# A change to a kernel

A Trainium2 kernel in raw Bass. Each change is traced through the code before it is run; then its result is given, and at the end why.

## The inputs

The reference program's inputs, by name, type and shape:

~~~text
L0_attn_hidden_states: float32 [4, 512, 256]
L0_attn_norm1_w: float32 [256]
L0_attn_in_proj_w: float32 [256, 1288]
L0_attn_conv_w: float32 [768, 4]
L0_attn_conv_b: float32 [768]
L0_attn_dt_bias: float32 [8]
L0_attn_A_log: float32 [8]
L0_attn_D_param: float32 [8]
L0_attn_mixer_norm_w: float32 [512]
L0_attn_out_proj_w: float32 [512, 256]
L0_attn_norm2_w: float32 [256]
L0_attn_gate_w: float32 [256, 704]
L0_attn_up_w: float32 [256, 704]
L0_attn_down_w: float32 [704, 256]
L0_ffn_gate_w: float32 [256, 8]
L0_ffn_w1: float32 [8, 256, 896]
L0_ffn_w2: float32 [8, 896, 256]
L0_ffn_w3: float32 [8, 256, 896]
~~~

## The kernel

This version passes the check below. Parts that the changes do not touch are left out, as marked.

~~~python
from contextlib import ExitStack
import numpy as np
import concourse.bass as bass
from concourse import mybir
P = 128
SEQS, SEQ = 4, 512
TOKENS = SEQS * SEQ
CH = SEQ // P
D = 256
KD = D // P
INNER = 512
HEADS, HD = 8, 64
STATE = 128
CONV = INNER + 2 * STATE
CB = CONV // P
TAPS = 4
PROJ = 2 * INNER + 2 * STATE + HEADS
INTER = 704
JB = -(-INTER // P)
E, TOP = 8, 2
M = 896
MB = M // P
HALF = M // 2
TILES = TOKENS * TOP // P + E - 1
LIST = TOKENS // P
SLOT_TILES = E * LIST + TILES - E - LIST + 1
EXPERT = 2 * KD * M + MB * D
EARLY = 2
LN_EPS, RMS_EPS = 1e-5, 1e-6
SERIES = 8
F32 = mybir.dt.float32
I32 = mybir.dt.int32
ALU = mybir.AluOpType
ACT = mybir.ActivationFunctionType
AX = mybir.AxisListType.X
C_ID, C_UPTO, C_AFTER, C_BEFORE, C_ONES = 0, P, 2 * P, 3 * P, 4 * P
C_RANK = 5 * P
C_LISTS = C_RANK + E
C_FULL = C_LISTS + E
C_TILE = C_FULL + LIST
C_ROW = C_TILE + TILES
C_TOKEN = C_ROW + 1
C_POW = C_TOKEN + SEQS * CH
N_CONST = C_POW + 4
V_N1, V_MN, V_N2 = 0, KD, KD + 4
V_CW = V_N2 + KD
V_CB = V_CW + CB * TAPS
V_DTB = V_CB + CB
V_ALOG = V_DTB + HEADS
V_D = V_ALOG + HEADS
N_VEC = V_D + HEADS
# ... lines 52 to 69 left out
class Steps:
    def __init__(self, eng, sem, length):
        self.eng, self.sem, self.length = eng, sem, length
    def start(self, n):
        self.n, self.k = n, 0
    def then(self, ins):
        self.k += 1
        assert self.k <= self.length
        ins.then_inc(self.sem, 1)
        self.eng.wait_ge(self.sem, self.n * self.length + self.k)
    def end(self):
        assert self.k == self.length, (self.k, self.length)
def nth(n, per, k):
    return n * per + (k + 1)
def build(nc, hidden, vecs, consts, empty, in_proj, out_proj, gate_w, up_w, down_w,
          router_w, w1, w2, w3, out):
    xn_rows = nc.dram_tensor("xn_rows", [TOKENS + P, D], F32).ap()
    lists = nc.dram_tensor("lists", [SLOT_TILES * P, 2], F32).ap()
    ctx = ExitStack()
    with ctx:
        def sem(name):
            return ctx.enter_context(nc.semaphore(name))
        COLS = 53200
        big = ctx.enter_context(nc.sbuf_tensor("big", [P, COLS], F32))
        at = [EARLY * EXPERT]
        def cols(*shape):
            n = int(np.prod(shape))
            a = at[0]
            at[0] += n
            assert at[0] <= COLS, at[0]
            v = big[:, a:a + n]
            if len(shape) == 2:
                v = v.rearrange("p (a b) -> p a b", b=shape[1])
            if len(shape) == 3:
                v = v.rearrange("p (a b c) -> p a b c", b=shape[1], c=shape[2])
            return v
# ... lines 106 to 115 left out
        xs = cols(INNER)
        xdt = cols(2, INNER)
        xdtd = cols(2, INNER)
        xsd = cols(2, INNER)
# ... lines 120 to 127 left out
        h1 = cols(CH, D)
        h2T = cols(KD, SEQ)
        sg = cols(2, SEQ)
        hid = cols(JB, SEQ)
        xn = cols(CH, D)
# ... lines 133 to 154 left out
        vec = cols(N_VEC)
        wr = cols(KD, E)
        aneg = cols(HEADS)
        zero = cols(D)
        lg, rd, re_, rp, req, rsc, o1, o2, rq, sel, rpos, radr, rt = (cols(CH, E) for _ in range(13))
# ... lines 160 to 186 left out
        def expert_cols(e, off, n):
            return big[:, bass.ds(e * EXPERT + off, n)]
        ps = ctx.enter_context(nc.psum_tensor("ps", [P, 8 * 512], F32))
        def bank(k, n=1):
            return ps[:, k * 512:(k + n) * 512]
        small_in, win_in, wout_in, wout_scaled, rest_in, x_first, x_rest = map(sem, ("small_in", "win_in", "wout_in", "wout_scaled", "rest_in", "x_first", "x_rest"))
        early_in, expert_in, lists_in, zeroed, pads_out = map(sem, ("early_in", "expert_in", "lists_in", "zeroed", "pads_out"))
        aneg_exp, aneg_ready, run_zero = map(sem, ("aneg_exp", "aneg_ready", "run_zero"))
        ln1_var, ln1_r, h_ready, hT_ps, hT0_taken, hT1_taken = map(sem, ("ln1_var", "ln1_r", "h_ready", "hT_ps", "hT0_taken", "hT1_taken"))
        cur_kept = sem("cur_kept")
        dt_ps, dt_taken, dt_abs, dt_exp, dA_ready, dec_ps, dec_taken = map(sem, ("dt_ps", "dt_taken", "dt_abs", "dt_exp", "dA_ready", "dec_ps", "dec_taken"))
        xbc_ps, tap_done, conv_taken, xc_ready = map(sem, ("xbc_ps", "tap_done", "conv_taken", "xc_ready"))
        z_ps, z_taken = map(sem, ("z_ps", "z_taken"))
        xs_ps, xs_taken, bg_ps, bg_taken, seg_ps, seg_taken = map(sem, ("xs_ps", "xs_taken", "bg_ps", "bg_taken", "seg_ps", "seg_taken"))
        mda_ready, xdt_ready, xdtd_ready, xsd_ready, em_ready = map(sem, ("mda_ready", "xdt_ready", "xdtd_ready", "xsd_ready", "em_ready"))
        y_ps, y_taken, s_ps, s_taken, y3_ready, y4_ready, ssy_ready, ry_ready = map(sem, ("y_ps", "y_taken", "s_ps", "s_taken", "y3_ready", "y4_ready", "ssy_ready", "ry_ready"))
        yT_ps, yT_taken, o_ps, o_taken, xh_ready, ssh_ready, rh_ready = map(sem, ("yT_ps", "yT_taken", "o_ps", "o_taken", "xh_ready", "ssh_ready", "rh_ready"))
        h2_ready, h2T_ps, h2T0_taken, h2T1_taken = map(sem, ("h2_ready", "h2T_ps", "h2T0_taken", "h2T1_taken"))
        gate_ps, gate_taken, up_ps, up_taken, down_ps, down_taken = map(sem, ("gate_ps", "gate_taken", "up_ps", "up_taken", "down_ps", "down_taken"))
        ln2_var, ln2_r, xn_ready, xn_out, x1_out = map(sem, ("ln2_var", "ln2_r", "xn_ready", "xn_out", "x1_out"))
        xnT_ps, xnT_taken, lg_ps, lg_taken = map(sem, ("xnT_ps", "xnT_taken", "lg_ps", "lg_taken"))
        route_d, route_e, sel_ready, pos_ps, pos_taken, rec_ready, rec_out = map(sem, ("route_d", "route_e", "sel_ready", "pos_ps", "pos_taken", "rec_ready", "rec_out"))
        ridx_ready, erow_ready, recg_in, recT_ps, ids_ready = map(sem, ("ridx_ready", "erow_ready", "recg_in", "recT_ps", "ids_ready"))
        gidx_ready, sidx_ready, xg_in, xT_ps, xT_taken = map(sem, ("gidx_ready", "sidx_ready", "xg_in", "xT_ps", "xT_taken"))
        a_ps, a_taken, b_ps, b_taken, eT_ps, eT0_taken, eT1_taken, yd_ps, yd_taken, y_added = map(sem, ("a_ps", "a_taken", "b_ps", "b_taken", "eT_ps", "eT0_taken", "eT1_taken", "yd_ps", "yd_taken", "y_added"))
        ln1_step, dt_step, conv_step, gm_step, y_step, s_step, a_step, ln2_step, route_step, table_step = map(sem, ("ln1_step", "dt_step", "conv_step", "gm_step", "y_step", "s_step", "a_step", "ln2_step", "route_step", "table_step"))
        pool_ln1, pool_ry, pool_rh = map(sem, ("pool_ln1", "pool_ry", "pool_rh"))
        def over_seqs(eng, body):
            body(0, False, True)
            with eng.Fori(1, SEQS - 1) as b:
                body(b, True, True)
            body(SEQS - 1, True, False)
        block = ctx.enter_context(nc.Block())
        @block.sync
        def _(sp):
            xv = hidden.rearrange("(t p) d -> p t d", p=P)
            sp.dma_start(x[:, 0:CH, :], xv[:, 0:CH, :]).then_inc(x_first, 16)
            sp.dma_start(cst, consts).then_inc(small_in, 16)
            sp.dma_start(vec, vecs).then_inc(small_in, 16)
            sp.dma_start(win, in_proj.rearrange("(k p) n -> p k n", p=P)).then_inc(win_in, 16)
            sp.dma_start(wout, out_proj.rearrange("(k p) n -> p k n", p=P)).then_inc(wout_in, 16)
            sp.dma_start(x[:, CH:, :], xv[:, CH:, :]).then_inc(x_rest, 16)
            sp.dma_start(wgate, gate_w.rearrange("(k p) n -> p k n", p=P)).then_inc(rest_in, 16)
            sp.dma_start(wup, up_w.rearrange("(k p) n -> p k n", p=P)).then_inc(rest_in, 16)
            sp.dma_start(wdown[:, 0:JB - 1, :], down_w[0:(JB - 1) * P, :].rearrange("(k p) n -> p k n", p=P)).then_inc(rest_in, 16)
            sp.dma_start(wdown[0:INTER - (JB - 1) * P, JB - 1, :], down_w[(JB - 1) * P:INTER, :]).then_inc(rest_in, 16)
            sp.dma_start(wr, router_w.rearrange("(k p) n -> p k n", p=P)).then_inc(rest_in, 16)
            sp.dma_start(lists, empty).then_inc(lists_in, 16)
            sp.wait_ge(zeroed, 1)
            sp.dma_start(xn_rows[TOKENS:, :], zero).then_inc(pads_out, 16)
            sp.dma_start(out[TOKENS:, :], zero).then_inc(pads_out, 16)
            def load_expert(e, done):
                a = e * EXPERT
                for w, off in ((w1, 0), (w3, KD * M)):
                    sp.dma_start(big[:, a + off:a + off + KD * M].rearrange("p (k n) -> p k n", k=KD),
                                 w[e].rearrange("(k p) n -> p k n", p=P)).then_inc(done, 16)
                sp.dma_start(big[:, a + 2 * KD * M:a + EXPERT].rearrange("p (k n) -> p k n", k=MB),
                             w2[e].rearrange("(k p) n -> p k n", p=P)).then_inc(done, 16)
            for e in range(EARLY):
                load_expert(e, early_in)
            x1_rows = out[0:TOKENS, :].rearrange("(t p) d -> p t d", p=P)
            xn_tiles = xn_rows[0:TOKENS, :].rearrange("(t p) d -> p t d", p=P)
            def body(b, prev, nxt):
                sp.wait_ge(down_taken, nth(b, CH, CH - 1))
                sp.dma_start(x1_rows[:, bass.ds(b * CH, CH), :], x[:, bass.ds(b * CH, CH), :]).then_inc(x1_out, 16)
                sp.wait_ge(xn_ready, nth(b, 1, 0))
                sp.dma_start(xn_tiles[:, bass.ds(b * CH, CH), :], xn).then_inc(xn_out, 16)
            over_seqs(sp, body)
            sp.wait_ge(x1_out, 16 * SEQS)
            sp.wait_ge(xn_out, 16 * SEQS)
            sp.wait_ge(lg_ps, SEQS * CH)
            for e in range(EARLY, E):
                if e > EARLY:
                    sp.wait_ge(expert_in, 48 * (e - EARLY))
                load_expert(e, expert_in)
            sp.wait_ge(pads_out, 32)
            sp.wait_ge(lists_in, 16)
        @block.tensor
        def _(pe):
            mm = nc.tensor.matmul
            def transposed(out_ap, in_ap, n=P):
                return nc.tensor.transpose(out_ap, in_ap, ident[0:n, 0:n])
            def hT_(n):
                pe.wait_ge(h_ready, nth(n, 1, 0))
                for k in range(KD):
                    for t in range(CH):
                        last = transposed(bank(2 + k)[:, t * P:(t + 1) * P], h[:, t, k * P:(k + 1) * P])
                    last.then_inc(hT_ps, 1)
            def dt_(n):
                pe.wait_ge(hT0_taken, nth(n, 1, 0))
                pe.wait_ge(hT1_taken, nth(n, 1, 0))
                for t in range(CH):
                    for k in range(KD):
                        last = mm(bank(1)[:, t * HEADS:(t + 1) * HEADS], hT[:, k, t * P:(t + 1) * P],
                                  win[:, k, PROJ - HEADS:PROJ], start=(k == 0), stop=(k == KD - 1))
                last.then_inc(dt_ps, 1)
            def dec_(n):
                pe.wait_ge(dA_ready, nth(n, 1, 0))
                for i, tri in enumerate((tri_after, tri_upto, ones)):
                    last = mm(bank(1)[:, i * CH * HEADS:(i + 1) * CH * HEADS], tri,
                              dA.rearrange("p a b -> p (a b)"), start=True, stop=True)
                last.then_inc(dec_ps, 1)
            def xbc_(n, j):
                if j >= 2:
                    pe.wait_ge(conv_taken, nth(n, CB, j - 2))
                for k in range(KD):
                    last = mm(bank(4 + j % 2), win[:, k, INNER + j * P:INNER + (j + 1) * P], hT[:, k, :],
                              start=(k == 0), stop=(k == KD - 1))
                last.then_inc(xbc_ps, 1)
            def z_(b, t):
                if t >= 2:
                    pe.wait_ge(z_taken, nth(b, CH, t - 2))
                elif t == 1:
                    pe.wait_ge(dec_taken, nth(b, 1, 0))
                for k in range(KD):
                    last = mm(bank(t % 2), hT[:, k, t * P:(t + 1) * P], win[:, k, 0:INNER],
                              start=(k == 0), stop=(k == KD - 1))
                last.then_inc(z_ps, 1)
            def front(b, c, prev):
                l = slice(c * P, (c + 1) * P)
                if c == 0:
                    pe.wait_ge(xc_ready, nth(b, CB, CB - 1))
                    if prev:
                        pe.wait_ge(gate_taken, b * JB)
                        pe.wait_ge(up_taken, b * JB)
                else:
                    pe.wait_ge(xs_taken, nth(b, CH, c - 1))
                    if prev and c >= 2:
                        pe.wait_ge(lg_taken, nth(b - 1, CH, c - 2))
                for j in range(4):
                    last = transposed(bank(2)[:, j * P:(j + 1) * P], xc[:, j, l])
                last.then_inc(xs_ps, 1)
                if c > 0:
                    pe.wait_ge(bg_taken, nth(b, CH, c - 1))
                transposed(bank(3)[:, 0:P], xc[:, 4, l])
                mm(bank(3)[:, P:2 * P], xc[:, 4, l], xc[:, 5, l], start=True, stop=True).then_inc(bg_ps, 1)
                pe.wait_ge(mda_ready, nth(b, CH, c))
                if c > 0:
                    pe.wait_ge(seg_taken, nth(b, CH, c - 1))
                elif prev:
                    pe.wait_ge(down_taken, b * CH)
                for i in range(2):
                    last = mm(bank(4 + i), tri_after, mda[:, c % 2, i * 512:(i + 1) * 512], start=True, stop=True)
                last.then_inc(seg_ps, 1)
            def back(b, c, prev):
# ... lines 332 to 340 left out
                pe.wait_ge(em_ready, nth(b, CH, c))
                pe.wait_ge(xdt_ready, nth(b, CH, c))
                for hh in range(HEADS):
                    last = mm(bank(6)[:, hh * HD:(hh + 1) * HD], em[:, c % 2, hh * P:(hh + 1) * P],
                              xdt[:, c % 2, hh * HD:(hh + 1) * HD], start=True, stop=True)
                last.then_inc(y_ps, 1)
                if c < CH - 1:
                    pe.wait_ge(xdtd_ready, nth(b, CH - 1, c))
                    if c == 0 and not prev:
                        pe.wait_ge(z_taken, CH)
                    mm(bank(1), bg[:, c % 2, 0:P], xdtd[:, c % 2, :], start=True, stop=True).then_inc(s_ps, 1)
            def yT_(b, c):
                pe.wait_ge(y4_ready, nth(b, CH, c))
                if c > 0:
                    pe.wait_ge(o_taken, nth(b, CH, c - 1))
                for j in range(4):
                    last = transposed(bank(0)[:, j * P:(j + 1) * P], yb[:, c % 2, j * P:(j + 1) * P])
                last.then_inc(yT_ps, 1)
            def out_(b, c):
                pe.wait_ge(yT_taken, nth(b, CH, c))
                if isinstance(b, int) and b == 0 and c == 0:
                    pe.wait_ge(wout_scaled, 1)
                for k in range(4):
                    last = mm(bank(0)[:, 0:D], yTs[:, k, :], wout[:, k, :], start=(k == 0), stop=(k == 3))
                last.then_inc(o_ps, 1)
            def xnT_(n, t, b=None):
                pe.wait_ge(xn_ready, nth(n, 1, 0))
                if b is not None and t < CH - 1:
                    pe.wait_ge(xs_taken, nth(b, CH, t + 1))
                elif t > 0:
                    pe.wait_ge(lg_taken, nth(n, CH, t - 1))
                for k in range(KD):
                    last = transposed(bank(2)[:, k * P:(k + 1) * P], xn[:, t, k * P:(k + 1) * P])
                last.then_inc(xnT_ps, 1)
            def logits(n, t):
                pe.wait_ge(xnT_taken, nth(n, CH, t))
                for k in range(KD):
                    last = mm(bank(2)[:, D:D + E], xnT[:, k, :], wr[:, k, :], start=(k == 0), stop=(k == KD - 1))
                last.then_inc(lg_ps, 1)
            def positions(n):
                pe.wait_ge(sel_ready, nth(n, 1, 0))
                s = sel.rearrange("p a b -> p (a b)")
                mm(bank(6)[:, 0:CH * E], tri_before, s, start=True, stop=True)
                mm(bank(6)[:, CH * E:2 * CH * E], ones, s, start=True, stop=True).then_inc(pos_ps, 1)
            def mlp_up(b, j, nxt):
                w = min(P, INTER - j * P)
                bk = 2 * (j % 2)
                if j == 0:
                    pe.wait_ge(h2T0_taken, nth(b, 1, 0))
                    pe.wait_ge(h2T1_taken, nth(b, 1, 0))
                    pe.wait_ge(o_taken, nth(b, CH, CH - 1))
                    if nxt:
                        pe.wait_ge(z_taken, nth(b + 1, CH, CH - 1))
# ... lines 394 to 403 left out
            def mlp_down(b, t):
                if t == 0:
                    pe.wait_ge(up_taken, nth(b, JB, JB - 1))
                if t >= 2:
                    pe.wait_ge(down_taken, nth(b, CH, t - 2))
                for j in range(JB):
                    w = min(P, INTER - j * P)
                    last = mm(bank(4 + t % 2)[:, 0:D], hid[0:w, j, t * P:(t + 1) * P], wdown[0:w, j, :],
                              start=(j == 0), stop=(j == JB - 1))
                last.then_inc(down_ps, 1)
# ... lines 414 to 427 left out
            def body(b, prev, nxt):
# ... lines 429 to 441 left out
                if prev:
                    pe.wait_ge(lg_taken, b * CH)
                if nxt:
                    pe.wait_ge(bg_taken, nth(b, CH, CH - 1))
# ... lines 446 to 454 left out
                if nxt:
                    pe.wait_ge(dt_taken, nth(b, 1, 1))
                    dec_(b + 1)
                    pe.wait_ge(o_taken, nth(b, CH, CH - 1))
                    z_(b + 1, 0)
                    z_(b + 1, 1)
# ... lines 461 to 475 left out
                    pe.wait_ge(bg_taken, nth(b, CH, CH - 1))
                    pe.wait_ge(seg_taken, nth(b, CH, CH - 1))
                for j in range(JB):
                    mlp_up(b, j, nxt)
                    if prev and j == 3:
                        positions(b - 1)
                if nxt:
                    pe.wait_ge(conv_taken, nth(b + 1, CB, CB - 1))
                for t in range(CH):
                    mlp_down(b, t)
            over_seqs(pe, body)
            pe.wait_ge(gate_taken, SEQS * JB)
            for t in range(CH):
                xnT_(SEQS - 1, t)
                logits(SEQS - 1, t)
            pe.wait_ge(pos_taken, SEQS - 1)
            positions(SEQS - 1)
            pe.wait_ge(recg_in, 16)
            for i in range(2):
                last = transposed(bank(7)[:, i * TILES:(i + 1) * TILES],
                                  recg[0:TILES, :].rearrange("t (s two) -> t two s", two=2)[:, i, :], TILES)
            last.then_inc(recT_ps, 1)
            pe.wait_ge(erow_ready, 1)
            pe.wait_ge(ids_ready, 1)
            pe.wait_ge(early_in, 48 * EARLY)
            def xT_(i):
                pe.wait_ge(xg_in, 16 * (i + 1))
                for k in range(KD):
                    last = transposed(bank(6)[:, k * P:(k + 1) * P], xg[:, k * P:(k + 1) * P])
                last.then_inc(xT_ps, 1)
            def up(e, off, bk, done):
                for k in range(KD):
                    for n in range(2):
                        last = mm(bank(bk + n)[:, 0:HALF], xT[:, k, :], expert_cols(e, off + k * M + n * HALF, HALF),
                                  start=(k == 0), stop=(k == KD - 1))
                last.then_inc(done, 1)
            def hT_turn(i):
                pe.wait_ge(b_taken, i + 1)
                for j in range(MB):
                    last = transposed(bank(4, 2)[:, j * P:(j + 1) * P], ha[:, j, :])
                last.then_inc(eT_ps, 1)
            def down(i, first=False):
                e = pe.value_load(erow[0:1, bass.ds(i, 1)], min_val=0, max_val=E - 1)
                pe.wait_ge(eT0_taken, i + 1)
                pe.wait_ge(eT1_taken, i + 1)
                if not first:
                    pe.wait_ge(yd_taken, i)
                for j in range(MB):
                    last = mm(bank(7)[:, 0:D], hTs[:, j, :], expert_cols(e, 2 * KD * M + j * D, D),
                              start=(j == 0), stop=(j == MB - 1))
                last.then_inc(yd_ps, 1)
# ... lines 527 to 551 left out
        def _(act):
            A = nc.scalar.activation
            act.wait_ge(small_in, 32)
            A(aneg, vec[:, V_ALOG:V_ALOG + HEADS], ACT.Exp).then_inc(aneg_exp, 1)
            def hT0(n):
                act.wait_ge(hT_ps, nth(n, 2, 0))
                A(hT[:, 0, :], bank(2), ACT.Copy, scale=vec[:, V_N1:V_N1 + 1]).then_inc(hT0_taken, 1)
            def dt_e(n):
                act.wait_ge(dt_abs, nth(n, 1, 0))
                A(dtu, dta, ACT.Exp, scale=-1.0).then_inc(dt_exp, 1)
            def dec_e(n):
                act.wait_ge(dec_ps, nth(n, 1, 0))
                A(dec.rearrange("p a b c -> p (a b c)"), bank(1)[:, 0:3 * CH * HEADS], ACT.Exp).then_inc(dec_taken, 1)
            def tap(n, j):
                act.wait_ge(xbc_ps, nth(n, CB, j))
                w = V_CW + j * TAPS + TAPS - 1
                A(xc[:, j, :], bank(4 + j % 2), ACT.Identity, scale=vec[:, w:w + 1],
                  bias=vec[:, V_CB + j:V_CB + j + 1]).then_inc(tap_done, 1)
            def conv_silu(n, j):
                act.wait_ge(conv_taken, nth(n, CB, j))
                A(xc[:, j, :], xc[:, j, :], ACT.Silu).then_inc(xc_ready, 1)
            def front(b, c):
                act.wait_ge(xs_ps, nth(b, CH, c))
                if not (isinstance(b, int) and b == 0 and c == 0):
                    act.wait_ge(xsd_ready, b * CH + c)
                A(xs, bank(2), ACT.Copy).then_inc(xs_taken, 1)
                act.wait_ge(bg_ps, nth(b, CH, c))
                A(bg[:, c % 2, :], bank(3)[:, 0:2 * P], ACT.Copy).then_inc(bg_taken, 1)
                act.wait_ge(seg_ps, nth(b, CH, c))
                A(em[:, c % 2, :], bank(4, 2), ACT.Exp).then_inc(seg_taken, 1)
            def z_silu(b, t):
                act.wait_ge(z_ps, nth(b, CH, t))
                A(sz[:, t, :], bank(t % 2), ACT.Silu).then_inc(z_taken, 1)
            def yT_copy(b, c):
                act.wait_ge(yT_ps, nth(b, CH, c))
                A(yTs.rearrange("p a b -> p (a b)"), bank(0), ACT.Copy).then_inc(yT_taken, 1)
            def xnT_copy(n, t):
                act.wait_ge(xnT_ps, nth(n, CH, t))
                A(xnT.rearrange("p k n -> p (k n)"), bank(2)[:, 0:D], ACT.Copy).then_inc(xnT_taken, 1)
            def square_y(b, c):
                act.wait_ge(y4_ready, nth(b, CH, c))
                A(junk_y, yb[:, c % 2, :], ACT.Square, accum_out=ssy[:, c:c + 1]).then_inc(ssy_ready, 1)
            def square_h(b, c):
                act.wait_ge(o_taken, nth(b, CH, c))
                if not (isinstance(b, int) and b == 0 and c == 0):
                    act.wait_ge(ssh_ready, b * CH + c)
                A(junk_h, h1[:, c, :], ACT.Square, accum_out=ssh[:, c:c + 1]).then_inc(ssh_ready, 1)
            def route_exp(n):
                act.wait_ge(route_d, nth(n, 1, 0))
                A(re_, rd, ACT.Exp).then_inc(route_e, 1)
            hT0(0)
# ... lines 603 to 613 left out
            def body(b, prev, nxt):
# ... lines 615 to 638 left out
                if nxt:
# ... lines 640 to 647 left out
                    z_silu(b + 1, 3)
                act.wait_ge(h2T_ps, nth(b, 2, 0))
                A(h2T[:, 0, :], bank(6), ACT.Copy, scale=vec[:, V_N2:V_N2 + 1]).then_inc(h2T0_taken, 1)
                if nxt:
                    conv_silu(b + 1, 2)
                    tap(b + 1, 4)
                    conv_silu(b + 1, 3)
                    tap(b + 1, 5)
                for j in range(JB):
                    w = min(P, INTER - j * P)
                    if nxt and j < 2:
                        conv_silu(b + 1, 4 + j)
                    act.wait_ge(gate_ps, nth(b, JB, j))
                    if j >= 2:
                        act.wait_ge(up_taken, nth(b, JB, j - 2))
                    A(sg[0:w, j % 2, :], bank(2 * (j % 2))[0:w, :], ACT.Silu).then_inc(gate_taken, 1)
            over_seqs(act, body)
            for t in range(CH):
                xnT_copy(SEQS - 1, t)
            route_exp(SEQS - 1)
            def xT_copy(i):
                act.wait_ge(xT_ps, i + 1)
                A(xT.rearrange("p k n -> p (k n)"), bank(6)[:, 0:D], ACT.Copy).then_inc(xT_taken, 1)
            def turn_tail(i):
                act.wait_ge(eT_ps, i + 1)
                A(hTs[:, 4:MB, :].rearrange("p a b -> p (a b)"), bank(5)[:, 0:(MB - 4) * P], ACT.Copy).then_inc(eT1_taken, 1)
            def tile(i, prev, nxt):
                act.wait_ge(a_ps, i + 1)
                if prev:
                    act.wait_ge(b_taken, i)
                A(sa, bank(0, 2).rearrange("p (a b) -> p a b", a=2)[:, :, 0:HALF], ACT.Silu).then_inc(a_taken, 1)
                if prev:
                    turn_tail(i - 1)
                if nxt:
                    xT_copy(i + 1)
# ... lines 683 to 689 left out
        def _(v):
            V = nc.vector
            idle = cols(8)
            def pass_wait(k):
                V.memset(idle[:, k:k + 1], 0.0)
# ... lines 695 to 712 left out
            def ln1_h(n):
                v.wait_ge(ln1_r, nth(n, 1, 0))
                for t in range(CH):
                    last = V.tensor_scalar(h[:, t, :], x[:, bass.ds(n * CH + t, 1), :].rearrange("p a d -> p (a d)"),
                                           mv[:, t, 0:1], rr[:, t:t + 1], ALU.subtract, ALU.mult)
                last.then_inc(h_ready, 1)
            def hT1(n):
                v.wait_ge(hT_ps, nth(n, 2, 1))
                V.tensor_scalar(hT[:, 1, :], bank(3), vec[:, V_N1 + 1:V_N1 + 2], None, ALU.mult).then_inc(hT1_taken, 1)
            def dt_abs_(n):
                v.wait_ge(dt_ps, nth(n, 1, 0))
                V.tensor_tensor(dtx, bank(1)[:, 0:CH * HEADS].rearrange("p (a b) -> p a b", b=HEADS),
                                vec[:, V_DTB:V_DTB + HEADS].unsqueeze(1).to_broadcast([P, CH, HEADS]), ALU.add).then_inc(dt_taken, 1)
                v.wait_ge(dt_taken, nth(n, 1, 0))
                V.scalar_tensor_tensor(dta, dtx, -1.0, dtx, ALU.mult, ALU.max).then_inc(dt_abs, 1)
            def dt_softplus(n):
# ... lines 729 to 742 left out
                dts_.end()
                V.tensor_tensor(dA, dtv, aneg.unsqueeze(1).to_broadcast([P, CH, HEADS]), ALU.mult).then_inc(dA_ready, 1)
            def conv_taps(n, j):
                conv.start(n * CB + j)
                v.wait_ge(tap_done, nth(n, CB, j))
                for s in range(1, TAPS):
                    w = V_CW + j * TAPS + TAPS - 1 - s
                    last = V.scalar_tensor_tensor(xc[:, j, s:SEQ], bank(4 + j % 2)[:, 0:SEQ - s], vec[:, w:w + 1],
                                                  xc[:, j, s:SEQ], ALU.mult, ALU.add)
                    if s < TAPS - 1:
                        conv.then(last)
                conv.end()
                last.then_inc(conv_taken, 1)
            def heads(a):
                return a.rearrange("p (h q) -> p h q", h=HEADS)
            def over_head(a, n=HD):
                return a.unsqueeze(2).to_broadcast([P, HEADS, n])
            def front(b, c):
                v.wait_ge(bg_taken, nth(b, CH, c))
                V.tensor_tensor(gm[:, c % 2, :], bg[:, c % 2, P:2 * P], tri_upto, ALU.mult).then_inc(gm_step, 1)
                v.wait_ge(gm_step, nth(b, CH, c))
                v.wait_ge(seg_taken, nth(b, CH, c))
                V.tensor_tensor(heads(em[:, c % 2, :]), heads(em[:, c % 2, :]),
                                gm[:, c % 2, :].unsqueeze(1).to_broadcast([P, HEADS, P]), ALU.mult).then_inc(em_ready, 1)
            def y_(b, c):
                v.wait_ge(y_ps, nth(b, CH, c))
                if c == 0:
                    V.tensor_copy(yb[:, 0, :], bank(6)).then_inc(y_taken, 1)
                else:
                    V.tensor_tensor(heads(yb[:, c % 2, :]), heads(bank(7)), over_head(dec[:, 1, c, :]), ALU.mult).then_inc(y_step, 1)
                    v.wait_ge(y_step, nth(b, CH - 1, c - 1))
                    V.tensor_tensor(yb[:, c % 2, :], yb[:, c % 2, :], bank(6), ALU.add).then_inc(y_taken, 1)
            def state(b, c):
                if c == 0:
                    v.wait_ge(s_ps, nth(b, CH - 1, c))
                    V.tensor_copy(st, bank(1)).then_inc(s_taken, 1)
                elif c < CH - 1:
                    V.tensor_tensor(heads(st), heads(st), over_head(dec[:, 2, c, :]), ALU.mult).then_inc(s_step, 1)
                    v.wait_ge(s_step, nth(b, CH - 2, c - 1))
                    v.wait_ge(s_ps, nth(b, CH - 1, c))
                    V.tensor_tensor(st, st, bank(1), ALU.add).then_inc(s_taken, 1)
            def decayed_x(b, c):
                v.wait_ge(xdt_ready, nth(b, CH, c))
                if c == 0:
                    v.wait_ge(dec_taken, nth(b, 1, 0))
                V.tensor_tensor(heads(xdtd[:, c % 2, :]), heads(xdt[:, c % 2, :]), over_head(dec[:, 0, c, :]), ALU.mult).then_inc(xdtd_ready, 1)
            def h1_(b, c):
                V.tensor_scalar(ab, x[:, bass.ds(b * CH + c, 1), :].rearrange("p a d -> p (a d)"),
                                cur_mv[:, c, 0:1], cur_rs[:, c:c + 1], ALU.subtract, ALU.mult).then_inc(a_step, 1)
                v.wait_ge(a_step, nth(b, CH, c))
                v.wait_ge(o_ps, nth(b, CH, c))
                v.wait_ge(ry_ready, nth(b, CH, c))
                V.scalar_tensor_tensor(h1[:, c, :], bank(0)[:, 0:D], ry[:, c:c + 1], ab, ALU.mult, ALU.add).then_inc(o_taken, 1)
            def logits(n, t):
                v.wait_ge(lg_ps, nth(n, CH, t))
                V.tensor_copy(lg[:, t, :], bank(2)[:, D:D + E]).then_inc(lg_taken, 1)
            def xn_(n):
                v.wait_ge(ln2_r, nth(n, 1, 0))
                if not (isinstance(n, int) and n == 0):
                    v.wait_ge(xn_out, 16 * n)
                for t in range(CH):
                    last = V.tensor_scalar(xn[:, t, :], x[:, bass.ds(n * CH + t, 1), :].rearrange("p a d -> p (a d)"),
                                           mv2[:, t, 0:1], rs2[:, t:t + 1], ALU.subtract, ALU.mult)
                last.then_inc(xn_ready, 1)
            def over_e(a):
                return a.unsqueeze(2).to_broadcast([P, CH, E])
            def over_t(a):
                return a.unsqueeze(1).to_broadcast([P, CH, E])
            def route_max(n):
                rt_.start(n)
                v.wait_ge(lg_taken, nth(n, CH, CH - 1))
                rt_.then(V.tensor_reduce(rmx, lg, AX, ALU.max))
                V.tensor_tensor(rd, lg, over_e(rmx), ALU.subtract).then_inc(route_d, 1)
            def pick(p, most, o, m):
                rt_.then(V.tensor_reduce(most, p, AX, ALU.max))
                rt_.then(V.tensor_tensor(req, p, over_e(most), ALU.is_equal))
                rt_.then(V.tensor_tensor(rsc, req, over_t(cst[:, C_RANK:C_RANK + E]), ALU.mult))
                rt_.then(V.tensor_reduce(m, rsc, AX, ALU.max))
                rt_.then(V.tensor_tensor(o, rsc, over_e(m), ALU.is_equal))
            def route_pick(n):
                v.wait_ge(route_e, nth(n, 1, 0))
                rt_.then(V.tensor_reduce(rsum, re_, AX, ALU.add))
                rt_.then(V.reciprocal(rrec, rsum))
                rt_.then(V.tensor_tensor(rp, re_, over_e(rrec), ALU.mult))
                pick(rp, p1, o1, rm1)
                rt_.then(V.scalar_tensor_tensor(rq, o1, -2.0, rp, ALU.mult, ALU.add))
                pick(rq, p2, o2, rm2)
                V.tensor_tensor(sel, o1, o2, ALU.add).then_inc(sel_ready, 1)
                rt_.then(V.tensor_tensor(ps12, p1, p2, ALU.add))
                rt_.then(V.reciprocal(pr12, ps12))
                if not (isinstance(n, int) and n == 0):
                    v.wait_ge(rec_out, 16 * CH * TOP * n)
                for k, p in enumerate((p1, p2)):
                    V.tensor_tensor(rec[:, :, k, 1], p, pr12, ALU.mult)
                    V.tensor_copy(rec[:, :, k, 0], cst[:, bass.ds(C_TOKEN + n * CH, CH)])
            def route_slots(n):
                v.wait_ge(pos_ps, nth(n, 1, 0))
                for t in range(CH):
                    V.tensor_tensor(rpos[:, t, :], bank(6)[:, t * E:(t + 1) * E], run, ALU.add)
                    last = V.tensor_tensor(run, run, bank(6)[:, (CH + t) * E:(CH + t + 1) * E], ALU.add)
                    if t < CH - 1:
                        rt_.then(last)
                last.then_inc(pos_taken, 1)
                v.wait_ge(pos_taken, nth(n, 1, 0))
                rt_.then(V.tensor_tensor(radr, rpos, over_t(cst[:, C_LISTS:C_LISTS + E]), ALU.add))
                for k, o in enumerate((o1, o2)):
                    rt_.then(V.tensor_tensor(rt, o, radr, ALU.mult))
                    rt_.then(V.tensor_reduce(slotf[:, :, k], rt, AX, ALU.add))
                V.tensor_copy(slot, slotf).then_inc(rec_ready, 1)
                rt_.end()
# ... lines 853 to 855 left out
            v.wait_ge(aneg_exp, 1)
            V.tensor_scalar(aneg, aneg, -1.0, None, ALU.mult).then_inc(aneg_ready, 1)
            v.wait_ge(aneg_ready, 1)
            ln1_stats(0)
# ... lines 860 to 866 left out
            def body(b, prev, nxt):
# ... lines 868 to 902 left out
                v.wait_ge(rh_ready, nth(b, 1, 0))
                v.wait_ge(xh_ready, nth(b, CH, CH - 1))
                for t in range(CH):
                    last = V.tensor_scalar(h1[:, t, :], h1[:, t, :], rh[:, t:t + 1], None, ALU.mult)
# ... lines 907 to 910 left out
                v.wait_ge(h2T_ps, nth(b, 2, 1))
                V.tensor_scalar(h2T[:, 1, :], bank(7), vec[:, V_N2 + 1:V_N2 + 2], None, ALU.mult).then_inc(h2T1_taken, 1)
                if nxt:
                    conv_taps(b + 1, 4)
# ... lines 915 to 924 left out
                for t in range(CH):
                    xt = x[:, bass.ds(b * CH + t, 1), :].rearrange("p a d -> p (a d)")
                    v.wait_ge(down_ps, nth(b, CH, t))
                    V.tensor_tensor(xt, xt, bank(4 + t % 2)[:, 0:D], ALU.add).then_inc(down_taken, 1)
                    v.wait_ge(down_taken, nth(b, CH, t))
                    pass_wait(1)
                    V.bn_stats(st6b[:, t, :], xt).then_inc(ln2_step, 1)
                v.wait_ge(ln2_step, nth(b, CH + 1, CH - 1))
                pass_wait(2)
                for t in range(CH):
                    last = V.bn_aggr(mv2[:, t, :], st6b[:, t, :])
                last.then_inc(ln2_step, 1)
                v.wait_ge(ln2_step, nth(b, CH + 1, CH))
                V.tensor_scalar_add(ve2, mv2[:, :, 1], LN_EPS).then_inc(ln2_var, 1)
            over_seqs(v, body)
            xn_(SEQS - 1)
            for t in range(CH):
                logits(SEQS - 1, t)
            route_max(SEQS - 1)
            route_pick(SEQS - 1)
            route_slots(SEQS - 1)
            tab.start(0)
            tab.then(V.tensor_tensor(full, run.unsqueeze(2).to_broadcast([P, E, LIST]),
                                     cst[:, C_FULL:C_FULL + LIST].unsqueeze(1).to_broadcast([P, E, LIST]), ALU.is_gt))
            tab.then(V.tensor_reduce(nt, full, AX, ALU.add))
            tab.then(V.tensor_scalar(nt, nt, 1.0, None, ALU.max))
            tab.then(V.tensor_tensor_scan(upto, ones[:, 0:E], nt, 0.0, ALU.mult, ALU.add))
            tab.then(V.tensor_scalar(ge[:, 0:E - 1], upto[:, 0:E - 1], cst[:, C_ROW:C_ROW + 1], None, ALU.is_le))
            tab.then(V.tensor_tensor(gn[:, 0:E - 1], ge[:, 0:E - 1], nt[:, 0:E - 1], ALU.mult))
            tab.then(V.tensor_reduce(scol, gn[:, 0:E - 1], AX, ALU.add))
            tab.then(V.tensor_reduce(ecol, ge[:, 0:E - 1], AX, ALU.add))
            tab.then(V.tensor_scalar(rcol, ecol, float(LIST), cst[:, C_ROW:C_ROW + 1], ALU.mult, ALU.add))
# ... lines 957 to 967 left out
            def turn_head(i):
                v.wait_ge(eT_ps, i + 1)
                V.tensor_copy(hTs[:, 0:4, :].rearrange("p a b -> p (a b)"), bank(4)).then_inc(eT0_taken, 1)
            def weigh(i, first=False):
                v.wait_ge(yd_ps, i + 1)
                if not first:
                    v.wait_ge(y_added, 16 * i)
                V.tensor_scalar(ys, bank(7)[:, 0:D], wts[:, bass.ds(i, 1)], None, ALU.mult).then_inc(yd_taken, 1)
            def tile(i, prev, second=False):
                if prev:
                    turn_head(i - 1)
                v.wait_ge(b_ps, i + 1)
                v.wait_ge(a_taken, i + 1)
                V.tensor_tensor(ha.rearrange("p a b -> p (a b)").rearrange("p (a b) -> p a b", a=2), sa,
                                bank(2, 2).rearrange("p (a b) -> p a b", a=2)[:, :, 0:HALF], ALU.mult).then_inc(b_taken, 1)
                if prev:
                    weigh(i - 1, second)
# ... lines 985 to 991 left out
        def _(g):
            G = nc.gpsimd
            idle = cols(8)
            def pass_wait(k):
                G.tensor_tensor(idle[:, k:k + 1], half[:, 0:1], half[:, 0:1], ALU.add)
            half = cst[:, C_POW:C_POW + 4]
            g_ln1 = Steps(g, pool_ln1, 4)
            def heads(a):
                return a.rearrange("p (h q) -> p h q", h=HEADS)
            def over_head(a, n=HD):
                return a.unsqueeze(2).to_broadcast([P, HEADS, n])
            def ln1_scales(n):
                g.wait_ge(ln1_var, nth(n, 1, 0))
                g_ln1.start(n)
                g_ln1.then(G.tensor_tensor(rs, ve, half, ALU.pow))
                g_ln1.then(G.tensor_tensor(t4a, rs, rs, ALU.mult))
                g_ln1.then(G.tensor_tensor(t4b, t4a, mv[:, :, 1], ALU.mult))
                pass_wait(0)
                G.tensor_scalar(t4a, t4b, 1.0, RMS_EPS, ALU.mult, ALU.add).then_inc(pool_rh, 1)
                g.wait_ge(pool_rh, nth(n, 1, 0))
                g_ln1.then(G.tensor_tensor(t4b, t4a, half, ALU.pow))
                g_ln1.end()
                G.tensor_tensor(rr, rs, t4b, ALU.mult).then_inc(ln1_r, 1)
            def masked_dA(n, c):
                g.wait_ge(dA_ready, nth(n, 1, 0))
                if not (isinstance(n, int) and n == 0 and c < 2):
                    g.wait_ge(seg_ps, n * CH + c - 1)
                G.tensor_tensor(heads(mda[:, c % 2, :]), tri_upto.unsqueeze(1).to_broadcast([P, HEADS, P]),
                                over_head(dA[:, c, :], P), ALU.mult).then_inc(mda_ready, 1)
            def scaled_x(b, c):
                g.wait_ge(xs_taken, nth(b, CH, c))
                G.tensor_tensor(heads(xdt[:, c % 2, :]), heads(xs), over_head(dtv[:, c, :]), ALU.mult).then_inc(xdt_ready, 1)
                G.tensor_tensor(heads(xsd[:, c % 2, :]), heads(xs), over_head(vec[:, V_D:V_D + HEADS]), ALU.mult).then_inc(xsd_ready, 1)
            def gated(b, c):
                g.wait_ge(xsd_ready, nth(b, CH, c))
                g.wait_ge(y_taken, nth(b, CH, c))
                G.tensor_tensor(yb[:, c % 2, :], yb[:, c % 2, :], xsd[:, c % 2, :], ALU.add).then_inc(y3_ready, 1)
                g.wait_ge(z_taken, nth(b, CH, c))
                g.wait_ge(y3_ready, nth(b, CH, c))
                G.tensor_tensor(yb[:, c % 2, :], yb[:, c % 2, :], sz[:, c, :], ALU.mult).then_inc(y4_ready, 1)
            def scale_y(b, c):
                g.wait_ge(ssy_ready, nth(b, CH, c))
                pass_wait(1)
                G.tensor_scalar(vy[:, c:c + 1], ssy[:, c:c + 1], 1.0 / INNER, RMS_EPS, ALU.mult, ALU.add).then_inc(pool_ry, 1)
                g.wait_ge(pool_ry, nth(b, CH + 1, c))
                G.tensor_tensor(ry[:, c:c + 1], vy[:, c:c + 1], half[:, 0:1], ALU.pow).then_inc(ry_ready, 1)
            def add_h1(b, c):
                xt = x[:, bass.ds(b * CH + c, 1), :].rearrange("p a d -> p (a d)")
                g.wait_ge(o_taken, nth(b, CH, c))
                G.tensor_tensor(xt, xt, h1[:, c, :], ALU.add).then_inc(xh_ready, 1)
            def scatter(n):
                g.wait_ge(lists_in, 16)
                g.wait_ge(rec_ready, nth(n, 1, 0))
                pass_wait(2)
                for t in range(CH):
                    for k in range(TOP):
                        G.indirect_dma_start(lists, bass.IndirectOffsetOnAxis(ap=slot[:, t, k:k + 1], axis=0),
                                             rec[:, t, k, :], None).then_inc(rec_out, 16)
            ln1_scales(0)
            g.wait_ge(wout_in, 16)
            for k in range(4):
                last = G.tensor_tensor(wout[:, k, :], wout[:, k, :], vec[:, V_MN + k:V_MN + k + 1].to_broadcast([P, D]), ALU.mult)
            last.then_inc(wout_scaled, 1)
            masked_dA(0, 0)
            masked_dA(0, 1)
            def body(b, prev, nxt):
                scaled_x(b, 0)
                for c in range(CH):
                    if c + 2 < CH:
                        masked_dA(b, c + 2)
                    if c + 1 < CH:
                        scaled_x(b, c + 1)
                    if c > 0:
                        scale_y(b, c - 1)
                    gated(b, c)
                    if c >= 2:
                        add_h1(b, c - 2)
                    if nxt and c == 1:
                        ln1_scales(b + 1)
                scale_y(b, CH - 1)
                add_h1(b, CH - 2)
                add_h1(b, CH - 1)
                g.wait_ge(ssh_ready, nth(b, CH, CH - 1))
                pass_wait(3)
                G.tensor_scalar(vh, ssh, 1.0 / D, RMS_EPS, ALU.mult, ALU.add).then_inc(pool_ry, 1)
                g.wait_ge(pool_ry, nth(b, CH + 1, CH))
                G.tensor_tensor(rh, vh, half, ALU.pow).then_inc(rh_ready, 1)
                if nxt:
                    masked_dA(b + 1, 0)
                    masked_dA(b + 1, 1)
                if prev:
                    scatter(b - 1)
                g.wait_ge(ln2_var, nth(b, 1, 0))
                G.tensor_tensor(rs2, ve2, half, ALU.pow).then_inc(ln2_r, 1)
            over_seqs(g, body)
            scatter(SEQS - 1)
            g.wait_ge(rec_out, 16 * CH * TOP * SEQS)
            g.wait_ge(ridx_ready, 1)
            G.indirect_dma_start(recg[0:TILES, :], None, lists.rearrange("(t s) two -> t (s two)", s=P),
                                 bass.IndirectOffsetOnAxis(ap=ridx[0:TILES, :], axis=0)).then_inc(recg_in, 16)
            g.wait_ge(ids_ready, 1)
            g.wait_ge(xn_out, 16 * SEQS)
            g.wait_ge(x1_out, 16 * SEQS)
            g.wait_ge(pads_out, 32)
            def gather(i):
                G.tensor_copy(gidx, ids[:, bass.ds(i, 1)]).then_inc(gidx_ready, 1)
                g.wait_ge(gidx_ready, i + 1)
                pass_wait(4)
                G.indirect_dma_start(xg, None, xn_rows, bass.IndirectOffsetOnAxis(ap=gidx, axis=0)).then_inc(xg_in, 16)
            def add_rows(i, first=False):
                g.wait_ge(yd_taken, i + 1)
                if not first:
                    g.wait_ge(y_added, 16 * i)
                    pass_wait(5)
                G.tensor_copy(sidx, ids[:, bass.ds(i, 1)]).then_inc(sidx_ready, 1)
                g.wait_ge(sidx_ready, i + 1)
                pass_wait(6)
                G.indirect_dma_start(out, bass.IndirectOffsetOnAxis(ap=sidx, axis=0), ys, None,
                                     compute_op=ALU.add, bounds_check=TOKENS + P - 1, oob_is_err=True).then_inc(y_added, 16)
            gather(0)
            g.wait_ge(xT_ps, 1)
# ... lines 1113 to 1124 left out
_VECTORS = ("L0_attn_norm1_w", "L0_attn_mixer_norm_w", "L0_attn_norm2_w")
def kernel(**inputs):
# ... lines 1127 to 1129 left out
    def down_partitions(v):
        return v.reshape(-1, P).T
    def all_partitions(v):
        return np.broadcast_to(v[None, :], (P, v.shape[0]))
# ... lines 1134 to 1147 left out
    args = [nc.dram_tensor(k, v.shape, mybir.dt.from_np(v.dtype), kind="ExternalInput").ap() for k, v in arrays.items()]
    out = nc.dram_tensor("out_rows", (TOKENS + P, D), F32, kind="ExternalOutput").ap()
# ... lines 1150 to 1153 left out
~~~

## The check

Each version is built for the chip and then run in the instruction-level simulator with its race detector on. The run must end, and the outputs must be finite and agree with the reference within bounds. A version can fail by a data race, a semaphore race, a deadlock, NaN or inf, wrong values, a read of memory that it has not written, or a refusal by the build. The simulator fills memory that was never written with NaN and refuses most reads of bytes that still belong to an earlier tile.

## Change 1, to the kernel above

~~~diff
--- before.py
+++ after.py
@@ -204,7 +204,7 @@
         h2_ready, h2T_ps, h2T0_taken, h2T1_taken = map(sem, ("h2_ready", "h2T_ps", "h2T0_taken", "h2T1_taken"))
         gate_ps, gate_taken, up_ps, up_taken, down_ps, down_taken = map(sem, ("gate_ps", "gate_taken", "up_ps", "up_taken", "down_ps", "down_taken"))
         ln2_var, ln2_r, xn_ready, xn_out, x1_out = map(sem, ("ln2_var", "ln2_r", "xn_ready", "xn_out", "x1_out"))
-        xnT_ps, xnT_taken, lg_ps, lg_taken = map(sem, ("xnT_ps", "xnT_taken", "lg_ps", "lg_taken"))
+        xnT_ps, xnT_taken, xnT1_taken, lg_ps, lg_taken = map(sem, ("xnT_ps", "xnT_taken", "xnT1_taken", "lg_ps", "lg_taken"))
         route_d, route_e, sel_ready, pos_ps, pos_taken, rec_ready, rec_out = map(sem, ("route_d", "route_e", "sel_ready", "pos_ps", "pos_taken", "rec_ready", "rec_out"))
         ridx_ready, erow_ready, recg_in, recT_ps, ids_ready = map(sem, ("ridx_ready", "erow_ready", "recg_in", "recT_ps", "ids_ready"))
         gidx_ready, sidx_ready, xg_in, xT_ps, xT_taken = map(sem, ("gidx_ready", "sidx_ready", "xg_in", "xT_ps", "xT_taken"))
@@ -254,7 +254,7 @@
             over_seqs(sp, body)
             sp.wait_ge(x1_out, 16 * SEQS)
             sp.wait_ge(xn_out, 16 * SEQS)
-            sp.wait_ge(lg_ps, SEQS * CH)
+            sp.wait_ge(lg_ps, (SEQS - 1) * CH + 1)
             for e in range(EARLY, E):
                 if e > EARLY:
                     sp.wait_ge(expert_in, 48 * (e - EARLY))
@@ -304,6 +304,8 @@
                 last.then_inc(z_ps, 1)
             def front(b, c, prev):
                 l = slice(c * P, (c + 1) * P)
+                if c > 0:
+                    pe.wait_ge(xsd_ready, nth(b, CH, c - 1))
                 if c == 0:
                     pe.wait_ge(xc_ready, nth(b, CB, CB - 1))
                     if prev:
@@ -363,11 +365,12 @@
                 for k in range(4):
                     last = mm(bank(0)[:, 0:D], yTs[:, k, :], wout[:, k, :], start=(k == 0), stop=(k == 3))
                 last.then_inc(o_ps, 1)
-            def xnT_(n, t, b=None):
+            def xnT_(n, t, b):
                 pe.wait_ge(xn_ready, nth(n, 1, 0))
-                if b is not None and t < CH - 1:
+                if t < CH - 1:
                     pe.wait_ge(xs_taken, nth(b, CH, t + 1))
-                elif t > 0:
+                    pe.wait_ge(xsd_ready, nth(b, CH, t + 1))
+                else:
                     pe.wait_ge(lg_taken, nth(n, CH, t - 1))
                 for k in range(KD):
                     last = transposed(bank(2)[:, k * P:(k + 1) * P], xn[:, t, k * P:(k + 1) * P])
@@ -485,9 +488,19 @@
                     mlp_down(b, t)
             over_seqs(pe, body)
             pe.wait_ge(gate_taken, SEQS * JB)
+            pe.wait_ge(down_taken, SEQS * CH)
+            pe.wait_ge(xn_ready, SEQS)
+            for k in range(KD):
+                for t in range(CH):
+                    last = transposed(bank(2 + k)[:, t * P:(t + 1) * P], xn[:, t, k * P:(k + 1) * P])
+                last.then_inc(xnT_ps, 1)
+            pe.wait_ge(xnT_taken, (SEQS - 1) * CH + 1)
+            pe.wait_ge(xnT1_taken, 1)
             for t in range(CH):
-                xnT_(SEQS - 1, t)
-                logits(SEQS - 1, t)
+                for k in range(KD):
+                    last = mm(bank(4)[:, t * E:(t + 1) * E], h2T[:, k, t * P:(t + 1) * P], wr[:, k, :],
+                              start=(k == 0), stop=(k == KD - 1))
+            last.then_inc(lg_ps, 1)
             pe.wait_ge(pos_taken, SEQS - 1)
             positions(SEQS - 1)
             pe.wait_ge(recg_in, 16)
@@ -573,8 +586,14 @@
             def front(b, c):
                 act.wait_ge(xs_ps, nth(b, CH, c))
                 if not (isinstance(b, int) and b == 0 and c == 0):
-                    act.wait_ge(xsd_ready, b * CH + c)
+                    act.wait_ge(xdt_ready, b * CH + c)
                 A(xs, bank(2), ACT.Copy).then_inc(xs_taken, 1)
+                if not (isinstance(b, int) and b == 0 and c < 2):
+                    act.wait_ge(y3_ready, b * CH + c - 1)
+                for hh in range(HEADS):
+                    q = slice(hh * HD, (hh + 1) * HD)
+                    last = A(xsd[:, c % 2, q], bank(2)[:, q], ACT.Copy, scale=vec[:, V_D + hh:V_D + hh + 1])
+                last.then_inc(xsd_ready, 1)
                 act.wait_ge(bg_ps, nth(b, CH, c))
                 A(bg[:, c % 2, :], bank(3)[:, 0:2 * P], ACT.Copy).then_inc(bg_taken, 1)
                 act.wait_ge(seg_ps, nth(b, CH, c))
@@ -662,8 +681,8 @@
                         act.wait_ge(up_taken, nth(b, JB, j - 2))
                     A(sg[0:w, j % 2, :], bank(2 * (j % 2))[0:w, :], ACT.Silu).then_inc(gate_taken, 1)
             over_seqs(act, body)
-            for t in range(CH):
-                xnT_copy(SEQS - 1, t)
+            act.wait_ge(xnT_ps, (SEQS - 1) * CH + 1)
+            A(h2T[:, 0, :], bank(2), ACT.Copy).then_inc(xnT_taken, 1)
             route_exp(SEQS - 1)
             def xT_copy(i):
                 act.wait_ge(xT_ps, i + 1)
@@ -793,6 +812,9 @@
                 v.wait_ge(o_ps, nth(b, CH, c))
                 v.wait_ge(ry_ready, nth(b, CH, c))
                 V.scalar_tensor_tensor(h1[:, c, :], bank(0)[:, 0:D], ry[:, c:c + 1], ab, ALU.mult, ALU.add).then_inc(o_taken, 1)
+                v.wait_ge(o_taken, nth(b, CH, c))
+                xt = x[:, bass.ds(b * CH + c, 1), :].rearrange("p a d -> p (a d)")
+                V.tensor_tensor(xt, xt, h1[:, c, :], ALU.add).then_inc(xh_ready, 1)
             def logits(n, t):
                 v.wait_ge(lg_ps, nth(n, CH, t))
                 V.tensor_copy(lg[:, t, :], bank(2)[:, D:D + E]).then_inc(lg_taken, 1)
@@ -938,8 +960,10 @@
                 V.tensor_scalar_add(ve2, mv2[:, :, 1], LN_EPS).then_inc(ln2_var, 1)
             over_seqs(v, body)
             xn_(SEQS - 1)
-            for t in range(CH):
-                logits(SEQS - 1, t)
+            v.wait_ge(xnT_ps, (SEQS - 1) * CH + 2)
+            V.tensor_copy(h2T[:, 1, :], bank(3)).then_inc(xnT1_taken, 1)
+            v.wait_ge(lg_ps, (SEQS - 1) * CH + 1)
+            V.tensor_copy(lg.rearrange("p a b -> p (a b)"), bank(4)[:, 0:CH * E]).then_inc(lg_taken, CH)
             route_max(SEQS - 1)
             route_pick(SEQS - 1)
             route_slots(SEQS - 1)
@@ -1021,7 +1045,6 @@
             def scaled_x(b, c):
                 g.wait_ge(xs_taken, nth(b, CH, c))
                 G.tensor_tensor(heads(xdt[:, c % 2, :]), heads(xs), over_head(dtv[:, c, :]), ALU.mult).then_inc(xdt_ready, 1)
-                G.tensor_tensor(heads(xsd[:, c % 2, :]), heads(xs), over_head(vec[:, V_D:V_D + HEADS]), ALU.mult).then_inc(xsd_ready, 1)
             def gated(b, c):
                 g.wait_ge(xsd_ready, nth(b, CH, c))
                 g.wait_ge(y_taken, nth(b, CH, c))
@@ -1035,10 +1058,6 @@
                 G.tensor_scalar(vy[:, c:c + 1], ssy[:, c:c + 1], 1.0 / INNER, RMS_EPS, ALU.mult, ALU.add).then_inc(pool_ry, 1)
                 g.wait_ge(pool_ry, nth(b, CH + 1, c))
                 G.tensor_tensor(ry[:, c:c + 1], vy[:, c:c + 1], half[:, 0:1], ALU.pow).then_inc(ry_ready, 1)
-            def add_h1(b, c):
-                xt = x[:, bass.ds(b * CH + c, 1), :].rearrange("p a d -> p (a d)")
-                g.wait_ge(o_taken, nth(b, CH, c))
-                G.tensor_tensor(xt, xt, h1[:, c, :], ALU.add).then_inc(xh_ready, 1)
             def scatter(n):
                 g.wait_ge(lists_in, 16)
                 g.wait_ge(rec_ready, nth(n, 1, 0))
@@ -1064,13 +1083,9 @@
                     if c > 0:
                         scale_y(b, c - 1)
                     gated(b, c)
-                    if c >= 2:
-                        add_h1(b, c - 2)
                     if nxt and c == 1:
                         ln1_scales(b + 1)
                 scale_y(b, CH - 1)
-                add_h1(b, CH - 2)
-                add_h1(b, CH - 1)
                 g.wait_ge(ssh_ready, nth(b, CH, CH - 1))
                 pass_wait(3)
                 G.tensor_scalar(vh, ssh, 1.0 / D, RMS_EPS, ALU.mult, ALU.add).then_inc(pool_ry, 1)
~~~

### Trace

1. The diff, hunk by hunk.
   - Semaphore `xnT1_taken` is added.
   - SP's wait before the late expert loads drops from `lg_ps` 16 to 13.
   - PE `front` gains a wait on `xsd_ready` for c > 0.
   - `xnT_` makes `b` required and also waits on `xsd_ready`.
   - The PE tail does 8 transposes into banks 2 and 3, then 8 matmuls into bank 4.
   - Act `front` waits on `xdt_ready` and writes `xsd` from bank 2 in 8 pieces, after a `y3_ready` wait.
   - The Act tail copies bank 2 to `h2T[:, 0]`.
   - V `h1_` adds `h1` into `x` and increments `xh_ready`.
   - The V tail copies bank 3 to `h2T[:, 1]` and bank 4 to `lg`, with `lg_taken` += 4.
   - GpSimd loses the `xsd` product and `add_h1`.

2. Semaphore total. The printed names add up to 121 with the new one, and the Trainium skill gives 256 per core. This closes.

3. SP wait. `lg_ps` gets 4 per sequence for n = 0..2, so 12, then one increment in the tail, 13 = `(SEQS - 1) * CH + 1`. The late experts cover columns 10752 to 43008, and `h2T`, `xn` and others are allocated from 10752 on. Can a load land on `h2T` while it is read? The increment sits on the last logits matmul. Matmuls complete in program order, and that group waits on both copies into `h2T`. The transposes that read `xn` come earlier. SP also waits for `x1_out` and `xn_out`. No load can come early.

4. Bank 2 in `front`. Act now reads bank 2 nine times per chunk: `xs`, then eight `xsd` pieces, with `xsd_ready` on the last. Who overwrites bank 2?
   - `front(b, c)` for c = 1, 2, 3 waits for `xsd_ready` at 4b + c, the count of chunk c-1.
   - `xnT_(b-1, t, b)` for t = 0, 1, 2 waits for 4b + t + 2, the count of chunk t+1. For t = 3 it waits for `lg_taken` of t = 2, whose logits follow the t = 2 transpose, already behind chunk 3's `xsd`.
   - `hT_(b+1)` with b = 0 has `pe.wait_ge(bg_taken, nth(b, CH, CH - 1))`. The `bg` copy follows the `xsd` pieces on Act, whose queue the Trainium skill's PSUM page calls strict FIFO. For b = 1, 2 the `lg_taken` wait covers it as well.
   - In the last sequence, `mlp_up` j = 1 writes bank 2 after the `lg_taken` and `bg_taken` waits.

   All overwriters are ordered.

5. `xs` and `xsd` reuse. `xs` has one slot, and its only remaining reader is the `xdt` product. The count `xdt_ready >= 4b + c` means chunk c-1 was read. At b = 0, c = 1 it is 1; at b = 1, c = 0 it is 4; at b = 3, c = 3 it is 15. `xsd[:, c % 2]` was last read by `gated` of chunk c-2, whose increment brings `y3_ready` to 4b + c - 1. At b = 0, c = 2 that is 1; at b = 1, c = 0 it is 3, chunk 2 of sequence 0, parity 0. Both are exact. GpSimd reads `xsd` after `g.wait_ge(xsd_ready, nth(b, CH, c))`.

6. Does the new `y3_ready` wait make a cycle? Act `front(b, 2)` needs `gated(b, 0)` as far as `y3_ready`. GpSimd reaches it after `scaled_x` of 0 and 1, which need Act fronts 0 and 1. It also needs `y_taken` of 0, hence PE `back(b, 0)`. Since `em` and `bg` have two slots and Act guards their reuse only by `seg_ps` and `bg_ps`, the passing code needs PE `back(c-2)` ahead of `front(c)`.
   Act `front(b, 3)` needs `gated(b, 1)`, which sits behind `scale_y(b, 0)`, hence Act's `square_y(b, 0)`. That must come before `front(b, 3)` on Act. The Act, V and PE body orders are partly left out. The printed GpSimd order uses chunk c-1's square in iteration c, which fits a square one chunk behind. No cycle follows from printed lines.

7. Wait targets across sequences. Act `front(b, 0)` and `front(b, 1)` need `y3_ready` 4b - 1 and 4b, both from the previous sequence. GpSimd produces them before that sequence's `scale_y(b, CH - 1)`, so they depend on no `front` of the new sequence. Single-engine increments on `xsd_ready` leave no ambiguity in the counts.

8. The `xsd` operands. `vec[:, V_D + hh]` is a [P, 1] scale, loaded before Act's `small_in` wait of 32. Copy with such a scale is already used in `hT0`. The eight 64-column pieces match `over_head`: same product, columns 0 to 511.

9. V `h1_`. `ab` reads `x`, `h1` is written with `o_taken`, then V waits on that same `o_taken` count before reading `h1`. `x` rows are written and `xh_ready` rises by 1, four per sequence. The reader waits for `nth(b, CH, CH - 1)` before scaling `h1`, so the unscaled `h1` is what is added, as before. Act's `square_h` only reads `h1`. Later down-projection additions to `x` come after the `xh_ready` wait, on V.

10. Waits removed from GpSimd: `o_taken` only. Did they protect `ry` or `rh`? `ry(b, c)` is written after `ssy_ready`, which follows `y4_ready` and V's `y_taken` of sequence b, behind V's use in b-1. `rh` follows `ssh_ready(b, 3)`, behind V's `o_taken`. `ssh[:, c]` of b+1 is written after `o_taken(b + 1, c)`, which needs `ry_ready` of b+1, issued by GpSimd after it read `ssh` for b. These remain ordered.

11. PE tail, banks. Banks 2 and 3 last held gate and up for j = 5. `gate_taken` 24 is waited on, and `up_taken` for j = 5 was waited on in `mlp_down`. Bank 4 last held the down output for t = 2; `down_taken` 16 frees it. `xnT_ps` goes 12 → 13 → 14: Act waits for 13 and reads bank 2 while PE may write bank 3, a different bank. V waits for 14. `xnT_taken` reaches 13 and `xnT1_taken` 1. The old `h2T` readers, the `mlp_up` matmuls, precede the transposes in PE order.

12. Values. Bank 2+k, columns tP to tP+127, hold `xn` chunk t, feature half k, transposed, so `h2T[:, k, t*P:...]` is the right stationary operand against `wr[:, k, :]`. Output for t is 8 columns of bank 4. Each `start` clears the bank's bits, but the k = 0, 1 pair of one t finishes before the next t starts, so no open group is hit. `lg` takes 32 columns in t, e order.

13. `lg_taken` by `CH`. 12 + 4 = 16 meets `route_max`'s `nth(3, 4, 3)` = 16. The skill's overview lists compute increments as 1. Whether an increment of 4 is refused is not settled by the printed code; no printed line shows a builder check. It remains a small risk.

14. Tail progress. V does `xn_(3)`, then waits 14 from PE; PE waits only for `xn_ready` 4, `down_taken` 16 and `gate_taken` 24. Act waits 13, then `route_d`, which V gives after `lg`. No cycle. Bank 4 is reused by `hT_turn` only after V's `b_taken`, later on V than the `lg` copy. Required `b` in `xnT_` affects only the body's calls, which are left out; the old `b is not None and t < CH - 1` test fits calls that pass `b`.

15. Weighing. No printed line yields a fault. The residual risks are a cycle through left-out Act order, and the increment of 4. The riskiest new access is Act's eight reads of bank 2 before the next transposes, closed by `pe.wait_ge(xsd_ready, nth(b, CH, c - 1))`. The forecast is a pass.

Verdict before the run: it passes the check (chance of passing: 84 in 100).

### Result

The version passed the check.

## Why change 1 passed

A near version failed with a data race:

~~~text
RaceCondition: Single-core race (core 0)
WRITE(big) without proper synchronization with prior op READ(big) which is Pool instruction #22, but this WRITE is only synchronized with Pool instructions through #21.
Prior Instruction I-3842 :  PL TensorTensor wait:S[y_taken]>=1 out=[dt.float32@big_set+38416:[[53200, 128], [1, 512]]] in=[dt.float32@big_set+38416:[[53200, 128], [1, 512]], dt.float32@big_set+32528:[[53200, 128], [1, 512]]] op=AluOpType.add  update:S[y3_ready]++1
[cut]
~~~

From that version to this one:

~~~diff
--- before.py
+++ after.py
@@ -589,4 +589,6 @@
                     act.wait_ge(xdt_ready, b * CH + c)
                 A(xs, bank(2), ACT.Copy).then_inc(xs_taken, 1)
+                if not (isinstance(b, int) and b == 0 and c < 2):
+                    act.wait_ge(y3_ready, b * CH + c - 1)
                 for hh in range(HEADS):
                     q = slice(hh * HD, (hh + 1) * HD)
~~~

The easiest place to break was the reuse of the two `xsd` slots. The product moved from Pool to Act, so Pool's own wait on `y3_ready` in `gated` no longer separates the `gated` read from the next write of the same half. For chunk c, Act already waits on `xdt_ready` at `b * CH + c`. That shows Pool has finished its instructions through the `xdt` product of chunk c-1. At c = 0, 2 and 3 Pool issues `gated` of chunk c-2 after that product, so this count says nothing about its read of `xsd`.

The line that keeps it right is `act.wait_ge(y3_ready, b * CH + c - 1)`. At b = 0, c = 2 it is 1, the increment of `gated(0, 0)`; at b = 1, c = 0 it is 3, chunk 2 of sequence 0, again half 0.

The near version lacks just this wait and its condition. Its message names the prior read: the Pool add waiting on `S[y_taken]>=1`, updating `y3_ready`, with a second 512-column input at 32528. That is `gated(0, 0)` reading `xsd`. The write is synchronised only through Pool #21 and the read is #22. The writer is not printed; it is likely Act's first `xsd` piece of chunk 2, with #21 likely the `xdt` product of chunk 1.

The deciding rule comes from the message and the code: a write on one engine needs a wait that covers another engine's last read of those bytes.

On a chip. No chip run of this version is shown, and a pass in the simulator leaves that open.

The trace in hindsight. The forecast was right. Step 5 decided it: it named `gated` of chunk c-2 as the last reader of the half being rewritten and checked the `y3_ready` targets 1 and 3, both for half 0. The target 1 belongs to the read in the near version's race.

Recounted and holding: 121 semaphores, `lg_ps` 13, `xnT_ps` 13 and 14, `lg_taken` 16, late expert columns 10752 to 43008. 

The pass settles two doubts left open: the increment by `CH` in step 13, which the build accepts, and the possible cycle in step 6. Step 6 rested on left-out Act, V and PE orders. So did parts of steps 4, 10 and 14: the body's calls, V's order between sequences, and the calls of `xnT_`.

To carry over. When the producer of a two-slot buffer moves to another engine, check that the new writer waits for the last reader of that slot; a count from an earlier instruction on the reader's engine does not cover it.
